# RWKV block between two products with a gated sum of adapters

A Trainium2 kernel in raw Bass, and a series of changes to it. Each change is traced through the code, then its result is given.

The kernel first builds one weight and one bias from `K` selected adapters. DMAs fill `sel` and `bias_sel`; the vector engine sums the gated adapters 2 to 7 into `ffn_sum`, the tensor engine adds adapters 0 and 1 and centres the result in `pair[1]`, and the scalar engine copies it to `ffn_t` and the bias to `bias_bc`. Each batch then passes through a first adapter product, time mixing with scans on the vector engine, channel mixing and a second adapter product before its store. The matmul results share four PSUM pairs of two banks, and `take` makes the tensor engine wait until the previous user that it recorded for a bank has been emptied. Every engine runs its own instruction stream, and explicit semaphore counts are all that orders the streams.

## The inputs

The reference program's inputs, by name, type and shape:

~~~text
L0_attn_x: float32 [8, 512, 256]
L0_attn_ln1_g: float32 [256]
L0_attn_ln1_b: float32 [256]
L0_attn_ln2_g: float32 [256]
L0_attn_ln2_b: float32 [256]
L0_attn_time_decay: float32 [256]
L0_attn_time_first: float32 [256]
L0_attn_tm_k: float32 [1, 1, 256]
L0_attn_tm_v: float32 [1, 1, 256]
L0_attn_tm_r: float32 [1, 1, 256]
L0_attn_Wk: float32 [256, 256]
L0_attn_Wv: float32 [256, 256]
L0_attn_Wr: float32 [256, 256]
L0_attn_Wo: float32 [256, 256]
L0_attn_cm_k: float32 [1, 1, 256]
L0_attn_cm_r: float32 [1, 1, 256]
L0_attn_Wck: float32 [1024, 256]
L0_attn_Wcr: float32 [256, 256]
L0_attn_Wcv: float32 [256, 1024]
L0_ffn_W: float32 [32, 256, 256]
L0_ffn_b: float32 [32, 256]
L0_ffn_ids: int32 [8]
L0_ffn_weights: float32 [8]
~~~

## The kernel

This version passes the check below. Parts that the changes do not touch are left out, as marked.

~~~python
import math
from contextlib import ExitStack
import concourse.bass as bass
from concourse import mybir
ALU = mybir.AluOpType
ACT = mybir.ActivationFunctionType
F32 = mybir.dt.float32
F32R = mybir.dt.float32r
P = 128
EPS = 1e-5
NEG = -1e38
BOUND = 40.0
VECTORS = ["ln1_g", "ln1_b", "ln2_g", "ln2_b", "time_decay", "time_first", "tm_k", "tm_v", "tm_r", "cm_k", "cm_r"]
def build(nc, x, xt, ffn_w, ffn_b, ids, gates, vectors, wk, wv, wr, wo, wcr, wck, wcv, out):
    B, T, C = x.shape
    HID = wck.shape[1]
    K = ids.shape[0]
    N_ADAPTERS = ffn_w.shape[0]
    CH = C // P
    NT = T // P
    HB = HID // P
    BANKS = 2
    TB = NT // BANKS
    PAD = T + 1
    X1 = 3
    XS = 3
    ROOT = C ** -0.5
    ON_ACT = 1
    ON_PE = 2
    SUMS_X1 = 2
    SUMS_X2 = B - 2
    LAST = B - 1
    LAST_PARTS = ((0, 1), (2,), (3,))
    EARLY = range(2, B)
    with ExitStack() as ctx:
        place = {}
        def sb(name, shape, dt=F32):
            tile = ctx.enter_context(nc.sbuf_tensor(name, shape, dt))
            place[name] = nc.sbuf_base - 4 * math.prod(shape[1:])
            return tile
        def in_place_of(other, name, shape):
            return nc.alloc_sbuf_tensor_at(name, shape, F32R, offset=place[other])
        def sem(name):
            return ctx.enter_context(nc.semaphore(name))
# ... lines 45 to 48 left out
        V = {n: vec[:, i, :] for i, n in enumerate(VECTORS)}
        MIXES = ("cm_k", "cm_r")
# ... lines 51 to 95 left out
        def by_channels(tile):
            return tile.rearrange("p t c -> p (t c)").rearrange("p (h t) -> p h t", h=CH)
        def by_tokens(tile):
            return tile.rearrange("p h t -> p (h t)").rearrange("p (t c) -> p t c", t=NT)
# ... lines 100 to 132 left out
        pair = [ctx.enter_context(nc.psum_tensor(f"pair{i}", [P, 2, T], F32)) for i in range(4)]
# ... lines 134 to 150 left out
            sem(n) for n in ("rboth_done", "negm_done", "shift1_done", "means_done", "vars_done", "both_done"))
        lowered_done, var_done = ({k: sem(f"{n}_{k}") for k in ("x1", "x2")} for n in ("lowered_done", "var_done"))
        xb_first, xb_done, x1_done, normed1, xa0_done, xa2_done, normeda, xs_done, x2_done, x3_done = (
            sem(n) for n in ("xb_first", "xb_done", "x1_done", "normed1", "xa0_done", "xa2_done", "normeda", "xs_done", "x2_done", "x3_done"))
        x2b_parts = [sem(f"x2b_done_{i}") for i in range(len(LAST_PARTS))]
        thc_done, kvs_done, y1s_done = sem("thc_done"), sem("kvs_done"), sem("y1s_done")
        y1_ps, y2_ps, o_ps, r_ps, kp_ps, vp_ps, cr_ps, kk_ps, kv_ps = (
            sem(n) for n in ("y1_ps", "y2_ps", "o_ps", "r_ps", "kp_ps", "vp_ps", "cr_ps", "kk_ps", "kv_ps"))
        turned1, turneda, turned2 = sem("turned1"), sem("turneda"), sem("turned2")
        x2t_hi_done, x2t_lo_done, s_ffn_lo = (sem(n) for n in ("x2t_hi_done", "x2t_lo_done", "s_ffn_lo"))
        h1_done, h2_done, d1_done = sem("h1_done"), sem("h2_done"), sem("d1_done")
        past_done = {m: sem(f"past_done_{m}") for m in MIXES}
        xk_done, xv_done, scaled_done, xr_done, xck_done, xcr_done = (
            sem(n) for n in ("xk_done", "xv_done", "scaled_done", "xr_done", "xck_done", "xcr_done"))
        xck_hi_done, xck_lo_done = sem("xck_hi_done"), sem("xck_lo_done")
        xcr_hi_done, xcr_lo_done, s_wcr_hi, s_wcr_lo = (sem(n) for n in ("xcr_hi_done", "xcr_lo_done", "s_wcr_hi", "s_wcr_lo"))
        kk_hi_done, kk_lo_done, s_wcv_lo = (sem(n) for n in ("kk_hi_done", "kk_lo_done", "s_wcv_lo"))
        relu_done, sq_done, thr_done = sem("relu_done"), sem("sq_done"), sem("thr_done")
        xv_hi_done, xv_lo_done, s_wv_hi, s_wv_lo = (sem(n) for n in ("xv_hi_done", "xv_lo_done", "s_wv_hi", "s_wv_lo"))
        pp_done, q_done, rect, low_done, held_done, eb_done, e_done = (
            sem(n) for n in ("pp_done", "q_done", "rect", "low_done", "held_done", "eb_done", "e_done"))
        bb_done, ev_done, aa_done, t1_done, den_done = (
            sem(n) for n in ("bb_done", "ev_done", "aa_done", "t1_done", "den_done"))
        ln_done, r0_done, dr0_done, rec_done, num_done, gated_done, rwkv_done = (
            sem(n) for n in ("ln_done", "r0_done", "dr0_done", "rec_done", "num_done", "gated_done", "rwkv_done"))
        def has(b):
            return 0 <= b < B
        def tok_dram(a, b):
            return a[b, :, :].rearrange("(t p) c -> p t c", p=P)
        def tok_bank(tile, i):
            return tile[:, i * TB:(i + 1) * TB, :]
        def bank3(bank):
            return bank.rearrange("p (t c) -> p t c", t=TB)
        PAIR = {"turn_x1": 2, "turn_x2": 3, "y1": 2, "y2": 2, "k": 2, "v": 3, "r": 0, "cr": 1, "kv": 3, "o": 0, "turn_xa": 1}
        PAIR_BUT = {("y1", 1): 1, ("y1", 2): 0, ("y1", 3): 1, ("y1", 5): 3, ("y1", 7): 3, ("turn_x2", LAST): 2}
        def pair_of(stage, b):
            return PAIR_BUT.get((stage, b), PAIR[stage])
        def bank_of(stage, b, i):
            return pair[pair_of(stage, b)][:, i, :]
        def key_pair(n):
            return 0 if n < HB // 2 else 1
        def key_bank(n):
            return pair[key_pair(n)][:, n % 2, :]
        LAST_KV = ((3, 0), (3, 1), (0, 0))
        LAST_Y2 = ((1, 0), (1, 1), (0, 1))
        def last_bank(banks, j):
            p, i = banks[j]
            return pair[p][:, i, 0:len(LAST_PARTS[j]) * C]
        def some_tiles(tile, j):
            return tile[:, LAST_PARTS[j][0]:LAST_PARTS[j][-1] + 1, :]
        def some_columns(j):
            return slice(LAST_PARTS[j][0] * P, (LAST_PARTS[j][-1] + 1) * P)
        def by_tiles(bank, j):
            return bank.rearrange("p (t c) -> p t c", t=len(LAST_PARTS[j]))
        def load_adapters(queue, numbers, biases_alone=(), biases=True):
            queue.wait_ge(s_ids, 16)
            held = {}
            def number(k):
                held[k] = queue.value_load(ids_row[0:1, k:k + 1], min_val=0, max_val=N_ADAPTERS - 1)
            for k in numbers:
                number(k)
                queue.dma_start(sel[:, k, :, :], ffn_w[held[k], :, :].rearrange("(h p) o -> p h o", p=P)).then_inc(s_sel[k], 16)
            if not biases:
                return
            for k in biases_alone:
                number(k)
            for k in (*numbers, *biases_alone):
                queue.dma_start(bias_sel[k:k + 1, :], ffn_b[held[k], :].rearrange("(a c) -> a c", a=1)).then_inc(s_bias_sel, 16)
        block = ctx.enter_context(nc.Block())
        @block.sync
        def _(sp):
            def load_x(b):
                if not has(b):
                    return
                if b >= X1:
                    sp.wait_ge(xs_done, BANKS * (b - X1 + 1))
                sp.dma_start(x1[b % X1][:, :, :], tok_dram(x, b)).then_inc(x_loaded[b % X1], 16)
            def load_xt(b):
                if not has(b):
                    return
                if b >= B - 2:
                    sp.wait_ge(y1_ps, 2 * (B - 1 - b) + 2)
                sp.dma_start(xt_of[b][:, :, :], xt[b, :, :].rearrange("(h p) t -> p h t", p=P)).then_inc(xt_loaded[b], 16)
            def store(b):
                if not has(b):
                    return
                for i in range(BANKS):
                    sp.wait_ge(x3_done, 2 * b + i + 1)
                    sp.dma_start(tok_bank(tok_dram(out, b), i), tok_bank(xs[b % XS], i)).then_inc(stored[b % XS], 16)
            def load_weight(n, dst, src):
                sp.dma_start(dst, src.rearrange("(h p) o -> p h o", p=P)).then_inc(s_wload[n], 16)
            sp.dma_start(ids_row[:, :], ids.rearrange("(a k) -> a k", a=1)).then_inc(s_ids, 16)
            load_adapters(sp, (0, 2, 4), (6,))
            load_x(0)
            load_xt(0)
            load_x(1)
            load_xt(1)
            load_weight("wk", wk_sb[:, :, :], wk)
            load_weight("wv", wv_sb[:, :, :], wv)
            load_xt(2)
            load_weight("wr", wr_sb[:, :, :], wr)
            load_weight("wo", wo_sb[:, :, :], wo)
            load_weight("wck", wck_raw, wck)
            load_xt(3)
            load_xt(4)
            load_xt(5)
            load_weight("wcr", wcr_raw, wcr)
            load_weight("wcv", wcv_sb[:, :, :], wcv)
            load_x(2)
            load_xt(7)
            load_xt(6)
            for e in range(B):
                load_x(e + 3)
                store(e - 1)
            for j in range(len(LAST_PARTS)):
                sp.wait_ge(x3_done, 2 * LAST + j + 1)
                sp.dma_start(some_tiles(tok_dram(out, LAST), j), some_tiles(xs[LAST % XS], j)).then_inc(stored[LAST % XS], 16)
            for i in range(XS):
                sp.wait_ge(stored[i], 16 * sum(len(LAST_PARTS) if b == LAST else BANKS for b in range(i, B, XS)))
        @block.tensor
        def _(pe):
            emptied = {}
            def take(p, i, signal, count):
                if (p, i) in emptied:
                    pe.wait_ge(*emptied[p, i])
                emptied[p, i] = (signal, count)
            def warm(p, n):
                for _ in range(n):
                    nc.tensor.matmul(pair[p][:, 0, 0:P], ident[:, :], ident[:, :], start=True, stop=True)
# ... lines 280 to 287 left out
            def to_tokens(stage, src, w, signal, b, filled, first=0):
                for i in range(BANKS):
                    take(pair_of(stage, b), i, signal, 2 * (b - first) + i + 1)
                    for t in range(TB):
                        tok = (i * TB + t) * P
                        for h in range(CH):
                            last = nc.tensor.matmul(bank_of(stage, b, i)[:, t * C:(t + 1) * C], src[:, h, tok:tok + P], w[:, h, :],
                                                    start=h == 0, stop=h == CH - 1)
                    last.then_inc(filled, 1)
# ... lines 297 to 306 left out
                    for t in range(TB):
                        last = three_passes(bank_of("y2", b, i)[:, t * C:(t + 1) * C], i * TB + t, x2t_hi, x2t_lo, ffn_hi, ffn_lo)
                    last.then_inc(y2_ps, 1)
            def to_channels(bank, src, w, o):
                for h in range(CH):
                    last = nc.tensor.matmul(bank, w[:, h, o * P:(o + 1) * P], src[:, h, :], start=h == 0, stop=h == CH - 1)
                return last
            def ffn_setup():
                pe.wait_ge(s_const, 4)
                warm(3, 16)
                pe.wait_ge(s_gated_centre, 1)
                for k in range(ON_PE):
                    pe.wait_ge(s_sel[k], 16)
                    for a in range(CH):
                        for h in range(CH):
                            nc.tensor.matmul(pair[1][:, a, 0:C], gated_centre[k][a != h], sel[:, k, h, :], start=k == 0 and h == 0, stop=False)
                warm(3, 8)
                pe.wait_ge(s_ffn_acc, K - ON_PE)
                for a in range(CH):
                    for h in range(CH):
                        last = nc.tensor.matmul(pair[1][:, a, 0:C], (centre_own if a == h else centre_other)[:, :], ffn_sum[:, h, :],
                                                start=False, stop=h == CH - 1)
                last.then_inc(s_ffn_ps, 1)
                pe.wait_ge(s_gate_rows, 1)
                pe.wait_ge(s_bias_sel, 16 * K)
                nc.tensor.matmul(pair[0][:, 0, 0:C], gate_rows[:, :], bias_sel[:, :], start=True, stop=True).then_inc(s_bias_ps, 1)
            def first_product(f):
                if f == 0:
                    pe.wait_ge(s_ffn, 1)
                pe.wait_ge(xt_loaded[f], 16)
                if f == EARLY[0]:
                    pe.wait_ge(s_bias, 1)
                if f in EARLY:
                    to_tokens("y1", xt_of[f], ffn_t, y1s_done, f, y1_ps, first=EARLY[0])
                else:
                    to_tokens("y1", xt_of[f], ffn_t, x1_done, f, y1_ps)
            def turn_x1(f):
                turn("turn_x1", normed, h1_done, f, normed1, turned1)
            def front(name, f, src, w, ready, signal, filled):
                if f == 0:
                    pe.wait_ge(s_wload["w" + name], 16)
# ... lines 348 to 352 left out
            def front_k(f):
                front("k", f, xk, wk_sb, xk_done, q_done, kp_ps)
# ... lines 355 to 372 left out
            def front_r(f):
                if f == 0:
                    pe.wait_ge(s_bias, 1)
                front("r", f, xr, wr_sb, xr_done, thr_done, r_ps)
            def output_product(f):
                if f == 0:
                    pe.wait_ge(s_wo, 1)
                pe.wait_ge(rwkv_done, 2 * f + 2)
                to_tokens("o", rwkv, wo_sb, xa2_done, f, o_ps)
            def turn_xa(f):
                turn("turn_xa", normed, h2_done, f, normeda, turneda)
            def channel_keys(e, numbers):
                if e == 0:
                    pe.wait_ge(s_wck_lo, CH)
# ... lines 387 to 398 left out
            def channel_gate(e):
                if e == 0:
                    pe.wait_ge(s_wcr_lo, 1)
                pe.wait_ge(xcr_lo_done, 2 * e + 2)
                for i in range(BANKS):
                    take(pair_of("cr", e), i, thc_done, 2 * e + i + 1)
                    for t in range(TB):
                        last = three_passes(bank_of("cr", e, i)[:, t * C:(t + 1) * C], i * TB + t, xcr_hi, xcr_lo, wcr_hi, wcr_lo)
                    last.then_inc(cr_ps, 1)
            def channel_values(e, t, part=range(HB)):
                i, tok = t // TB, t * P
                if t == 0 and e == 0:
                    pe.wait_ge(s_wcv, 1)
                if t % TB == 0 and 0 in part:
                    take(PAIR["kv"], i, kvs_done, 2 * e + i + 1)
# ... lines 414 to 420 left out
            def turn_x2(e):
                turn("turn_x2", xs[e % XS], x2t_lo_done, e, x2_done, turned2)
            def last_values(j, t, part):
# ... lines 424 to 430 left out
                for n in part:
# ... lines 432 to 436 left out
                    if t == 0:
                        pe.wait_ge(kk_lo_done, n + 1)
                    last = nc.tensor.matmul(dst, kk_lo[:, n, tok], high, start=False, stop=n == HB - 1)
                if t == LAST_PARTS[j][-1] and HB - 1 in part:
                    last.then_inc(kv_ps, 1)
            def last_turn(j):
# ... lines 443 to 445 left out
                else:
                    pe.wait_ge(x2t_lo_done, 2 * LAST + j)
                pe.wait_ge(x2_done, 2 * LAST + j + 1)
                for h in range(CH):
# ... lines 450 to 452 left out
            def last_second(j):
                pe.wait_ge(x2t_lo_done, 2 * LAST + j + 1)
                p, i = LAST_Y2[j]
                take(p, i, x3_done, 2 * LAST + j + 1)
# ... lines 457 to 459 left out
            def second_product(e):
                if e == 0:
                    pe.wait_ge(s_ffn_lo, 1)
                pe.wait_ge(x2t_lo_done, 2 * e + 2)
                second_tokens(e)
            ffn_setup()
# ... lines 466 to 517 left out
            last_turn(1)
            last_values(2, 3, range(HB // 2, HB))
            last_second(1)
            last_turn(2)
            last_second(2)
        @block.scalar
        def _(act):
            act.dma_start(gates_bc[:, :], gates.rearrange("(a k) -> a k", a=1).broadcast_to([P, K])).then_inc(s_gates, 16)
            act.dma_start(gate_col[:, :], gates.rearrange("(k a) -> k a", a=1)).then_inc(s_small, 16)
            load_adapters(act, (1, 3, 5), (7,))
            act.dma_start(vec[:, :, :], vectors).then_inc(s_vec, 16)
            act.wait_ge(s_vec, 16)
            nc.scalar.activation(growth[:, :], V["time_decay"], ACT.Exp).then_inc(s_growth, 1)
            def setup_first():
                act.wait_ge(s_ffn_ps, 1)
                nc.scalar.activation(ffn_t[:, :, :], pair[1][:, :, 0:C], ACT.Copy).then_inc(s_ffn, 1)
                act.wait_ge(s_bias_ps, 1)
                nc.scalar.activation(bias_bc[:, :], pair[0][:, 0, 0:C], ACT.Copy).then_inc(s_bias, 1)
            def setup_second():
                act.wait_ge(s_ffn, 1)
                nc.scalar.activation(ffn_hi[:, :, :], ffn_t[:, :, :], ACT.Copy).then_inc(s_ffn, 1)
            def setup_wo():
                act.wait_ge(s_wload["wo"], 16)
                nc.scalar.activation(wo_sb[:, :, :], wo_sb[:, :, :], ACT.Copy, scale=0.5).then_inc(s_wo, 1)
            def setup_wv():
                act.wait_ge(s_wload["wv"], 16)
                nc.scalar.activation(wv_hi[:, :, :], wv_sb[:, :, :], ACT.Copy).then_inc(s_wv_hi, 1)
            def value_input_high(f):
                for h in range(CH):
                    act.wait_ge(xv_done, 2 * f + h + 1)
                    if h == 0:
                        act.wait_ge(gated_done, 2 * (f - 1) + 2)
                    nc.scalar.activation(xv_hi[:, h, :], xv[:, h, :], ACT.Copy).then_inc(xv_hi_done, 1)
            def setup_wcv():
                act.wait_ge(s_wload["wcv"], 16)
                nc.scalar.activation(wcv_sb[:, :, :], wcv_sb[:, :, :], ACT.Copy, scale=0.5).then_inc(s_wcv, 1)
            def stats_x(b):
                act.wait_ge(x_loaded[b % X1], 16 * (b // X1 + 1))
                act.wait_ge(rstd_done["x"], b)
                if b > 1:
                    act.wait_ge(gated_done, 2 * (b - 2) + 2)
                for t in range(NT):
                    nc.scalar.activation(thr.rearrange("p h t -> p (h t)")[:, t * C:(t + 1) * C], x1[b % X1][:, t, :], ACT.Identity, scale=-ROOT / C,
                                         accum_out=mean_x[:, t:t + 1]).then_inc(means_done, 1)
                for t in range(NT):
                    act.wait_ge(means_done, NT * (b - ON_ACT) + t + 1)
                    last = nc.scalar.activation(e_v[:, t // TB, t % TB * C:(t % TB + 1) * C], x1[b % X1][:, t, :], ACT.Square, scale=ROOT, bias=mean_x[:, t:t + 1],
                                                accum_out=var_x[:, t:t + 1])
                last.then_inc(vars_done, 1)
# ... lines 567 to 572 left out
            def squares_x1(b):
                for t in range(NT):
                    row_squares("x1", x1[b % X1], b - SUMS_X1, t, b - 1)
            def squares_x2(e, tiles):
                for t in tiles:
                    row_squares("x2", xs[e % XS], e, t, e + 1)
            def keep_first(b):
                for i in range(BANKS):
                    act.wait_ge(y1_ps, 2 * b + (BANKS if b >= B - 2 else i + 1))
                    nc.scalar.activation(tok_bank(y1s[b], i), bank3(bank_of("y1", b, i)), ACT.Copy).then_inc(y1s_done, 1)
            def h1_of(f):
                for h in range(CH):
# ... lines 585 to 602 left out
            def setup_wck():
                act.wait_ge(s_wload["wck"], 16)
                nc.scalar.activation(wck_hi[:, :, :], wck_raw, ACT.Copy).then_inc(s_wck_hi, 1)
            def past_ck(f):
                act.wait_ge(kp_ps, 2 * f + 2)
                past_of("cm_k", f, xck, (xck_lo_done, 2 * f))
            def key_input_high(f):
                for h in range(CH):
                    act.wait_ge(xck_done, 2 * f + h + 1)
                    if f > 0 and h == 0:
                        act.wait_ge(kk_ps, HB * f)
                    nc.scalar.activation(xck_hi[:, h, :], xck[:, h, :], ACT.Copy).then_inc(xck_hi_done, 1)
            def past_cr(f):
                past_of("cm_r", f, xcr, (cr_ps, 2 * f))
            def setup_wcr():
                act.wait_ge(s_wload["wcr"], 16)
                nc.scalar.activation(wcr_hi[:, :, :], wcr_raw, ACT.Copy).then_inc(s_wcr_hi, 1)
            def gate_input_high(f):
                for h in range(CH):
                    act.wait_ge(xcr_done, 2 * f + h + 1)
                    if f > 0 and h == 0:
                        act.wait_ge(cr_ps, 2 * f)
                    nc.scalar.activation(xcr_hi[:, h, :], xcr[:, h, :], ACT.Copy).then_inc(xcr_hi_done, 1)
            def residual_of(f):
                act.wait_ge(shift1_done, f + 1)
# ... lines 628 to 634 left out
            def key_relu(e, n):
                if n == 0:
                    act.wait_ge(*((kv_ps, 2 * (e - 1) + 2) if e > 0 else (s_wck_lo, CH)))
                if e == 0 and n == HB - 1:
                    act.wait_ge(s_wcr_lo, 1)
                act.wait_ge(kk_ps, HB * e + n + 1)
                nc.scalar.activation(kk[:, n, :], key_bank(n), ACT.Relu).then_inc(relu_done, 1)
            def key_square(e, n):
                act.wait_ge(relu_done, HB * e + n + 1)
                nc.scalar.activation(kk[:, n, :], kk[:, n, :], ACT.Square).then_inc(sq_done, 1)
            def last_key_parts(n):
                act.wait_ge(relu_done, HB * LAST + n + 1)
                nc.scalar.activation(kk_hi[:, n, :], kk[:, n, :], ACT.Square).then_inc(kk_hi_done, 1)
                key_square(LAST, n)
            def last_weight_high():
                act.wait_ge(s_wcv, 1)
                act.wait_ge(xs_done, BANKS * LAST)
                for i in range(2):
                    last = nc.scalar.activation(wcv_hi[i][:, :, :], wcv_sb[:, i * HB // 2:(i + 1) * HB // 2, :], ACT.Copy)
                last.then_inc(s_wcv, 1)
            def channel_gate(e):
                if e > 0:
                    act.wait_ge(x2_done, 2 * (e - 1) + 2)
                for i in range(BANKS):
                    act.wait_ge(cr_ps, 2 * e + i + 1)
                    nc.scalar.activation(tok_bank(thc, i), bank3(bank_of("cr", e, i)), ACT.Tanh, scale=0.5).then_inc(thc_done, 1)
            def rough_reciprocal(f):
                act.preload_act_table_set("natural_log_exp_and_others")
                for h in range(CH):
# ... lines 664 to 668 left out
            def x2t_of(e):
                for h in range(CH):
                    act.wait_ge(turned2, 2 * e + h + 1)
                    if e > 0 and h == 0:
                        act.wait_ge(y2_ps, 2 * e)
                    nc.scalar.activation(x2t_hi[:, h, :], bank_of("turn_x2", e, h), ACT.Copy).then_inc(x2t_hi_done, 1)
            def last_high(j):
                act.wait_ge(turned2, 2 * LAST + j + 1)
                if j == 0:
                    act.wait_ge(y2_ps, 2 * LAST)
                nc.scalar.activation(x2t_hi[:, :, some_columns(j)], pair[pair_of("turn_x2", LAST)][:, :, some_columns(j)], ACT.Copy).then_inc(x2t_hi_done, 1)
            def time_gate(f):
                act.wait_ge(vp_ps, 2 * f + 2)
                for h in range(CH):
                    act.wait_ge(r_ps, 2 * f + h + 1)
                    nc.scalar.activation(thr[:, h, :], bank_of("r", f, h), ACT.Tanh, scale=0.5).then_inc(thr_done, 1)
            def scaled_difference(f):
                for c in range(CH):
                    act.wait_ge(xk_done, 2 * f + c + 1)
                    act.wait_ge(xv_done, 2 * f + c + 1)
                    nc.scalar.activation(xr[:, c, :], xr[:, c, :], ACT.Identity, scale=V["tm_r"][:, c:c + 1]).then_inc(scaled_done, 1)
            def state_exponentials(f, h):
# ... lines 691 to 697 left out
                if h == CH - 1:
                    act.wait_ge(low_done, f + 1)
                nc.scalar.activation(eb_s[:, h, 0:T], eb_s[:, h, 0:T], ACT.Exp, scale=-1.0 if h < CH - 1 else 1.0).then_inc(eb_done, 1)
            def token_exponential(f, h):
                act.wait_ge(held_done, 2 * f + h + 1)
                nc.scalar.activation(e_v[:, h, 0:T], e_v[:, h, 0:T], ACT.Exp, scale=-1.0, bias=V["time_first"][:, h:h + 1]).then_inc(e_done, 1)
# ... lines 704 to 803 left out
        def _(dve):
            def tile_stats(kind, tile, t):
                return nc.vector.bn_stats(bn[kind][:, t, :], tile[:, t, :])
# ... lines 807 to 819 left out
            def stats_x(b):
                dve.wait_ge(x_loaded[b % X1], 16 * (b // X1 + 1))
                for t in range(NT):
                    last = tile_stats("x", x1[b % X1], t)
                last.then_inc(bn_done["x"], 1)
                aggregate("x", b)
            def ffn_weights():
                dve.wait_ge(s_gates, 16)
                nc.vector.tensor_scalar(gates_bc[:, :], gates_bc[:, :], 0.5, None, ALU.mult).then_inc(s_gates, 1)
                dve.wait_ge(s_small, 16)
                dve.wait_ge(s_const, 2)
                nc.vector.tensor_scalar(gate_rows[:, :], gate_rows[:, :], gate_col[:, 0:1], 0.5, ALU.mult, ALU.mult).then_inc(s_gate_rows, 1)
                dve.wait_ge(s_gates, 17)
                dve.wait_ge(s_const, 4)
                for k in range(ON_PE):
                    for i, centre in enumerate((centre_own, centre_other)):
                        last = nc.vector.tensor_scalar(gated_centre[k][i], centre[:, :], gates_bc[:, k:k + 1], None, ALU.mult)
                last.then_inc(s_gated_centre, 1)
                for k in range(ON_PE, K):
                    dve.wait_ge(s_sel[k], 16)
                    g = gates_bc[:, k:k + 1]
                    if k == ON_PE:
                        nc.vector.tensor_scalar(ffn_sum[:, :, :], sel[:, k, :, :], g, None, ALU.mult).then_inc(s_ffn_acc, 1)
                    else:
                        dve.wait_ge(s_ffn_acc, k - ON_PE)
                        nc.vector.scalar_tensor_tensor(ffn_sum[:, :, :], sel[:, k, :, :], g, ffn_sum[:, :, :], ALU.mult, ALU.add).then_inc(s_ffn_acc, 1)
                dve.wait_ge(s_growth, 1)
                nc.vector.tensor_scalar(decay[:, :], growth[:, :], -1.0, None, ALU.mult).then_inc(s_decay, 1)
                nc.vector.tensor_scalar(lowest[:, :], V["time_first"], -BOUND, None, ALU.add).then_inc(s_decay, 1)
            def pads():
                dve.wait_ge(s_ffn_ps, 1)
                nc.vector.memset(pp[:, :, 0:1], NEG)
                nc.vector.memset(aa[:, :, 0:1], 0.0)
                nc.vector.memset(bb[:, :, 0:1], 0.0).then_inc(s_pads, 1)
            def add_first(b, part=range(BANKS)):
                tile = x1[b % X1]
                dve.wait_ge(rstd_done["x"], b + 1)
                if b == 0:
                    dve.wait_ge(xb_first, 1)
                for i in part:
                    if b > 0:
                        dve.wait_ge(xb_done, BANKS * (b - 1) + i + 1)
                    if b in EARLY:
                        dve.wait_ge(y1s_done, 2 * (b - EARLY[0]) + i + 1)
                        product = tok_bank(y1s[b], i)
                    else:
                        dve.wait_ge(y1_ps, 2 * b + i + 1)
                        product = bank3(bank_of("y1", b, i))
                    for t in range(i * TB, (i + 1) * TB):
                        last = nc.vector.scalar_tensor_tensor(tile[:, t, :], product[:, t % TB, :], rstd_x[b % 2][:, t:t + 1], tile[:, t, :], ALU.mult, ALU.add,
                                                              accum_out=sums["x1"][:, t:t + 1] if b >= SUMS_X1 else None)
                    last.then_inc(x1_done, 1)
            def stats_x1(b, part=range(BANKS)):
                for i in part:
                    dve.wait_ge(x1_done, 2 * b + i + 1)
                    for t in range(i * TB, (i + 1) * TB):
                        last = tile_stats("x1", x1[b % X1], t)
                if BANKS - 1 in part:
                    last.then_inc(bn_done["x1"], 1)
                    if b > 0:
                        dve.wait_ge(shift1_done, b)
                    aggregate("x1", b)
# ... lines 882 to 908 left out
            def wkv_exponents(f):
                for h in range(CH):
                    dve.wait_ge(kp_ps, 2 * f + h + 1)
                    nc.vector.tensor_tensor_scan(pp[:, h, 1:PAD], decay[:, h:h + 1].to_broadcast([P, T]), bank_of("k", f, h),
                                                 NEG, ALU.add, ALU.max).then_inc(pp_done, 1)
                    dve.wait_ge(pp_done, 2 * f + h + 1)
                    nc.vector.tensor_tensor(q[:, h, 0:T], pp[:, h, 0:T], bank_of("k", f, h), ALU.subtract).then_inc(q_done, 1)
            def wkv_states(f):
                for h in range(CH):
                    dve.wait_ge(eb_done, 2 * f + h + 1)
                    nc.vector.tensor_tensor_scan(bb[:, h, 1:PAD], eb_s[:, h, 0:T], eb_v[:, h, 0:T], 0.0, ALU.mult, ALU.add).then_inc(bb_done, 1)
                    dve.wait_ge(vp_ps, 2 * f + h + 1)
                    nc.vector.tensor_tensor(ev[:, h, 0:T], eb_v[:, h, 0:T], bank_of("v", f, h), ALU.mult).then_inc(ev_done, 1)
            def wkv_denominator(f):
                for h in range(CH):
                    dve.wait_ge(e_done, 2 * f + h + 1)
                    dve.wait_ge(bb_done, 2 * f + h + 1)
                    nc.vector.tensor_tensor(den[:, h, :], e_v[:, h, 0:T], bb[:, h, 0:T], ALU.add).then_inc(den_done, 1)
            def wkv_sums(f):
                for h in range(CH):
                    dve.wait_ge(ev_done, 2 * f + h + 1)
                    nc.vector.tensor_tensor_scan(aa[:, h, 1:PAD], eb_s[:, h, 0:T], ev[:, h, 0:T], 0.0, ALU.mult, ALU.add).then_inc(aa_done, 1)
            def wkv_numerator(f):
                for h in range(CH):
                    nc.vector.tensor_tensor(q[:, h, 0:T], e_v[:, h, 0:T], bank_of("v", f, h), ALU.mult).then_inc(t1_done, 1)
                for h in range(CH):
                    dve.wait_ge(aa_done, 2 * f + h + 1)
                    dve.wait_ge(t1_done, 2 * f + h + 1)
                    nc.vector.tensor_tensor(q[:, h, 0:T], q[:, h, 0:T], aa[:, h, 0:T], ALU.add).then_inc(num_done, 1)
            def wkv_quotient(f):
                for h in range(CH):
                    dve.wait_ge(r0_done, 2 * f + h + 1)
                    nc.vector.tensor_tensor(eb_s[:, h, 0:T], den[:, h, :], eb_v[:, h, 0:T], ALU.mult).then_inc(dr0_done, 1)
                for h in range(CH):
                    dve.wait_ge(dr0_done, 2 * f + h + 1)
                    nc.vector.scalar_tensor_tensor(eb_s[:, h, 0:T], eb_s[:, h, 0:T], 2.0, eb_v[:, h, 0:T], ALU.subtract, ALU.mult,
                                                   reverse0=True).then_inc(rec_done, 1)
            def wkv_gated(f):
                for h in range(CH):
# ... lines 948 to 973 left out
                        last.then_inc(normeda, 1)
            def channel_mix(m, dst, f, done):
                for c in range(CH):
                    dve.wait_ge(past_done[m], 2 * f + c + 1)
                    nc.vector.scalar_tensor_tensor(dst[:, c, :], h2[:, c, 1:PAD], V[m][:, c:c + 1], dst[:, c, :], ALU.mult, ALU.add).then_inc(done, 1)
            def key_weight_rest(h):
                dve.wait_ge(s_wck_hi, 1)
                nc.vector.tensor_tensor(wck_lo[:, h, :], wck_raw[:, h, :], wck_hi[:, h, :].bitcast(F32), ALU.subtract).then_inc(s_wck_lo, 1)
            def second_weight_rest():
                dve.wait_ge(s_ffn, 2)
                dve.wait_ge(y1_ps, BANKS * B)
                nc.vector.tensor_tensor(ffn_lo[:, :, :], ffn_t[:, :, :], ffn_hi[:, :, :].bitcast(F32), ALU.subtract).then_inc(s_ffn_lo, 1)
            def second_rest(e):
                for h in range(CH):
                    dve.wait_ge(x2t_hi_done, 2 * e + h + 1)
                    nc.vector.tensor_tensor(x2t_lo[:, h, :], bank_of("turn_x2", e, h), x2t_hi[:, h, :].bitcast(F32), ALU.subtract).then_inc(x2t_lo_done, 1)
            def last_rest(j):
                dve.wait_ge(x2t_hi_done, 2 * LAST + j + 1)
                nc.vector.tensor_tensor(x2t_lo[:, :, some_columns(j)], pair[pair_of("turn_x2", LAST)][:, :, some_columns(j)],
                                        x2t_hi[:, :, some_columns(j)].bitcast(F32), ALU.subtract).then_inc(x2t_lo_done, 1)
            def mix_ck(f):
                channel_mix("cm_k", xck, f, xck_done)
# ... lines 996 to 1001 left out
            def value_weight_rest():
                dve.wait_ge(s_wv_hi, 1)
                dve.wait_ge(vp_ps, CH)
                nc.vector.tensor_tensor(wv_lo[:, :, :], wv_sb[:, :, :], wv_hi[:, :, :].bitcast(F32), ALU.subtract).then_inc(s_wv_lo, 1)
            def value_input_rest(f):
                for h in range(CH):
                    dve.wait_ge(xv_hi_done, 2 * (f - 1) + h + 1)
                    nc.vector.tensor_tensor(xv_lo[:, h, :], xv[:, h, :], xv_hi[:, h, :].bitcast(F32), ALU.subtract).then_inc(xv_lo_done, 1)
            def gate_weight_rest():
                dve.wait_ge(s_wcr_hi, 1)
                nc.vector.tensor_tensor(wcr_lo[:, :, :], wcr_raw, wcr_hi[:, :, :].bitcast(F32), ALU.subtract).then_inc(s_wcr_lo, 1)
            def gate_input_rest(f):
                for h in range(CH):
                    dve.wait_ge(xcr_hi_done, 2 * f + h + 1)
                    nc.vector.tensor_tensor(xcr_lo[:, h, :], xcr[:, h, :], xcr_hi[:, h, :].bitcast(F32), ALU.subtract).then_inc(xcr_lo_done, 1)
            def mix_cr(f):
                channel_mix("cm_r", xcr, f, xcr_done)
# ... lines 1019 to 1049 left out
                dve.wait_ge(x2_done, 2 * LAST + j + 1)
                for t in LAST_PARTS[j]:
                    last = tile_stats("x2", xs[LAST % XS], t)
                last.then_inc(bn_done["x2"], 1)
                aggregate("x2", LAST, LAST_PARTS[j], j)
            def last_bias(j):
                nc.vector.tensor_tensor(some_tiles(x2b, j), some_tiles(xs[LAST % XS], j),
                                        bias_bc[:, :].rearrange("p (a c) -> p a c", a=1).broadcast_to([P, len(LAST_PARTS[j]), C]), ALU.add).then_inc(x2b_parts[j], 1)
            def last_weight_rest():
                dve.wait_ge(s_wcv, 2)
                for i in range(2):
                    some = slice(i * HB // 2, (i + 1) * HB // 2)
                    last = nc.vector.tensor_tensor(wcv_lo[:, some, :], wcv_sb[:, some, :], wcv_hi[i][:, :, :].bitcast(F32), ALU.subtract)
                last.then_inc(s_wcv_lo, 1)
            def last_key_rest(n):
                dve.wait_ge(kk_hi_done, n + 1)
                dve.wait_ge(sq_done, HB * LAST + n + 1)
                nc.vector.tensor_tensor(kk_lo[:, n, :], kk[:, n, :], kk_hi[:, n, :].bitcast(F32), ALU.subtract).then_inc(kk_lo_done, 1)
            def add_second(e, i):
                dve.wait_ge(rstd_done["x2"], e + 1)
# ... lines 1070 to 1075 left out
            def last_add(j):
                dve.wait_ge(rstd_done["x2"], LAST + j + 1)
                dve.wait_ge(x2b_parts[j], LAST + 1 if j < BANKS else 1)
                dve.wait_ge(y2_ps, 2 * LAST + j + 1)
                for t in LAST_PARTS[j]:
                    last = nc.vector.scalar_tensor_tensor(xs[LAST % XS][:, t, :], by_tiles(last_bank(LAST_Y2, j), j)[:, t - LAST_PARTS[j][0], :], rstd["x2"][:, t:t + 1],
                                                          x2b[:, t, :], ALU.mult, ALU.add)
                last.then_inc(x3_done, 1)
            def bias_to_first():
                dve.wait_ge(s_bias, 1)
                nc.vector.tensor_tensor(x1[0][:, :, :], x1[0][:, :, :],
                                        bias_bc[:, :].rearrange("p (a c) -> p a c", a=1).broadcast_to([P, NT, C]), ALU.add).then_inc(xb_first, 1)
            ffn_weights()
            stats_x(0)
            bias_to_first()
            pads()
            add_first(0, (0,))
            stats_x1(0, (0,))
            add_first(0, (1,))
            stats_x1(0, (1,))
            norm_first(0)
            add_first(1)
            mixes(0)
            dve.wait_ge(s_pads, 1)
            dve.wait_ge(s_decay, 2)
            wkv_exponents(0)
# ... lines 1102 to 1187 left out
        def _(pool):
            nc.gpsimd.memset(ident[:, :], 0.0).then_inc(s_const, 1)
            nc.gpsimd.memset(gate_rows[:, :], 1.0).then_inc(s_const, 1)
            nc.gpsimd.memset(centre_other[:, :], -1.0 / C)
            pool.wait_ge(s_const, 1)
            nc.gpsimd.affine_select(out=ident[:, :], in_=ident[:, :], compare_op=ALU.not_equal, fill=1.0, base=0,
                                    pattern=[[-1, P]], channel_multiplier=1).then_inc(s_const, 1)
            pool.wait_ge(s_const, 3)
            nc.gpsimd.tensor_tensor(centre_own[:, :], ident[:, :], centre_other[:, :], ALU.add).then_inc(s_const, 1)
            nc.gpsimd.memset(nhalf[:, :], -0.5).then_inc(s_const, 1)
            nc.gpsimd.memset(h1[:, :, 0:1], 0.0).then_inc(s_const, 1)
            pool.wait_ge(s_const, 6)
            load_adapters(pool, (6, 7), biases=False)
            def inverse_root(dst, src, power, done):
                nc.gpsimd.tensor_tensor(dst, src, power, ALU.pow).then_inc(done, 1)
            def inverse_std(kind, b):
                pool.wait_ge(vare_done[kind], b + 1)
                dst = rstd_x[b % 2] if kind == "x" else rstd[kind]
                inverse_root(dst[:, :], vare[kind][:, :], nhalf[:, :], rstd_done[kind])
            def lower(kind, i, done, count):
                pool.wait_ge(done, count)
                nc.gpsimd.tensor_scalar(lowered[kind][:, :], sums[kind][:, :], -ROOT / C, None, ALU.mult).then_inc(lowered_done[kind], 1)
            def add_eps(kind, i):
                pool.wait_ge(var_done[kind], NT * (i + 1))
                nc.gpsimd.tensor_scalar(vare[kind][:, :], var_of[kind][:, :], EPS, None, ALU.add).then_inc(vare_done[kind], 1)
# ... lines 1213 to 1234 left out
            def add_bias(dst, tile, tiles, done):
                nc.gpsimd.tensor_tensor(dst, tile, bias_bc[:, :].rearrange("p (a c) -> p a c", a=1).broadcast_to([P, tiles, C]), ALU.add).then_inc(done, 1)
# ... lines 1237 to 1243 left out
            def bias_to_x(b, i):
                pool.wait_ge(rstd_done["x"], b + 1)
                add_bias(tok_bank(x1[b % X1], i), tok_bank(x1[b % X1], i), TB, xb_done)
# ... lines 1247 to 1251 left out
            def mix_r(f):
                for c in range(CH):
                    pool.wait_ge(scaled_done, 2 * f + c + 1)
                    nc.gpsimd.tensor_tensor(xr[:, c, :], xr[:, c, :], h1[:, c, 0:T], ALU.add).then_inc(xr_done, 1)
# ... lines 1256 to 1273 left out
            inverse_x(1)
            pool.wait_ge(s_bias, 1)
            bias_to_x(1, 0)
            bias_to_x(1, 1)
# ... lines 1278 to 1325 left out
_INS = ["x", "xt", "ffn_w", "ffn_b", "ids", "gates", "vectors", "wk", "wv", "wr", "wo", "wcr", "wck", "wcv"]
def kernel(**inputs):
# ... lines 1328 to 1331 left out
    def given(name):
        return _np.asarray(inputs[name])
    def turned(name):
        return given(name).T
# ... lines 1336 to 1348 left out
    for name in _INS:
        a = _np.ascontiguousarray(laid[name])
        arrays[f"in_{name}_dram"] = a
        args.append(nc.dram_tensor(f"in_{name}_dram", a.shape, _mybir.dt.from_np(a.dtype), kind="ExternalInput").ap())
    shape = laid["x"].shape
    args.append(nc.dram_tensor("out_0_dram", shape, _mybir.dt.from_np(_np.dtype("float32")), kind="ExternalOutput").ap())
# ... lines 1355 to 1358 left out
~~~

## The check

Each version is built for the chip and then run in the instruction-level simulator with its race detector on. The run must end, and the outputs must be finite and agree with the reference within bounds. A version can fail by a data race (a PSUM bank conflict among them), a semaphore race, a deadlock, NaN or inf, wrong values, a read of memory that it has not written, or a refusal by the build. The simulator fills memory that was never written with NaN and refuses most reads of bytes that still belong to an earlier tile.

## Change 1, to the kernel above

~~~diff
--- before.py
+++ after.py
@@ -157,7 +157,7 @@
         y1_ps, y2_ps, o_ps, r_ps, kp_ps, vp_ps, cr_ps, kk_ps, kv_ps = (
             sem(n) for n in ("y1_ps", "y2_ps", "o_ps", "r_ps", "kp_ps", "vp_ps", "cr_ps", "kk_ps", "kv_ps"))
         turned1, turneda, turned2 = sem("turned1"), sem("turneda"), sem("turned2")
-        x2t_hi_done, x2t_lo_done, s_ffn_lo = (sem(n) for n in ("x2t_hi_done", "x2t_lo_done", "s_ffn_lo"))
+        x2t_hi_done, x2t_lo_done, s_ffn_hi, s_ffn_lo = (sem(n) for n in ("x2t_hi_done", "x2t_lo_done", "s_ffn_hi", "s_ffn_lo"))
         h1_done, h2_done, d1_done = sem("h1_done"), sem("h2_done"), sem("d1_done")
         past_done = {m: sem(f"past_done_{m}") for m in MIXES}
         xk_done, xv_done, scaled_done, xr_done, xck_done, xcr_done = (
@@ -202,19 +202,13 @@
             return slice(LAST_PARTS[j][0] * P, (LAST_PARTS[j][-1] + 1) * P)
         def by_tiles(bank, j):
             return bank.rearrange("p (t c) -> p t c", t=len(LAST_PARTS[j]))
-        def load_adapters(queue, numbers, biases_alone=(), biases=True):
+        def load_adapters(queue, numbers):
             queue.wait_ge(s_ids, 16)
             held = {}
-            def number(k):
+            for k in numbers:
                 held[k] = queue.value_load(ids_row[0:1, k:k + 1], min_val=0, max_val=N_ADAPTERS - 1)
+                queue.dma_start(sel[:, k, :, :], ffn_w[held[k], :, :].rearrange("(h p) o -> p h o", p=P)).then_inc(s_sel[k], 16)
             for k in numbers:
-                number(k)
-                queue.dma_start(sel[:, k, :, :], ffn_w[held[k], :, :].rearrange("(h p) o -> p h o", p=P)).then_inc(s_sel[k], 16)
-            if not biases:
-                return
-            for k in biases_alone:
-                number(k)
-            for k in (*numbers, *biases_alone):
                 queue.dma_start(bias_sel[k:k + 1, :], ffn_b[held[k], :].rearrange("(a c) -> a c", a=1)).then_inc(s_bias_sel, 16)
         block = ctx.enter_context(nc.Block())
         @block.sync
@@ -240,7 +234,7 @@
             def load_weight(n, dst, src):
                 sp.dma_start(dst, src.rearrange("(h p) o -> p h o", p=P)).then_inc(s_wload[n], 16)
             sp.dma_start(ids_row[:, :], ids.rearrange("(a k) -> a k", a=1)).then_inc(s_ids, 16)
-            load_adapters(sp, (0, 2, 4), (6,))
+            load_adapters(sp, range(0, K, 2))
             load_x(0)
             load_xt(0)
             load_x(1)
@@ -524,7 +518,7 @@
         def _(act):
             act.dma_start(gates_bc[:, :], gates.rearrange("(a k) -> a k", a=1).broadcast_to([P, K])).then_inc(s_gates, 16)
             act.dma_start(gate_col[:, :], gates.rearrange("(k a) -> k a", a=1)).then_inc(s_small, 16)
-            load_adapters(act, (1, 3, 5), (7,))
+            load_adapters(act, range(1, K, 2))
             act.dma_start(vec[:, :, :], vectors).then_inc(s_vec, 16)
             act.wait_ge(s_vec, 16)
             nc.scalar.activation(growth[:, :], V["time_decay"], ACT.Exp).then_inc(s_growth, 1)
@@ -1197,7 +1191,6 @@
             nc.gpsimd.memset(nhalf[:, :], -0.5).then_inc(s_const, 1)
             nc.gpsimd.memset(h1[:, :, 0:1], 0.0).then_inc(s_const, 1)
             pool.wait_ge(s_const, 6)
-            load_adapters(pool, (6, 7), biases=False)
             def inverse_root(dst, src, power, done):
                 nc.gpsimd.tensor_tensor(dst, src, power, ALU.pow).then_inc(done, 1)
             def inverse_std(kind, b):
~~~

The change drops the GpSimd queue's loads of adapters 6 and 7, has the sync and scalar queues load every even and odd adapter's weights and biases, and declares a semaphore `s_ffn_hi`. Two things are to be checked: whether each `s_sel[k]` and `s_bias_sel` still reach exactly the counts waited for, and whether no engine waits on `s_ffn_hi` without a matching increment.

The weight loop of `load_adapters` issues one load per number with `.then_inc(s_sel[k], 16)`, and the bias loop one per number with `.then_inc(s_bias_sel, 16)`. The kernel names adapters 0 to 7, so `K` is 8: `range(0, K, 2)` gives 0, 2, 4, 6 to the sync queue and `range(1, K, 2)` gives 1, 3, 5, 7 to the scalar queue. The lists are disjoint and the GpSimd call is gone, so each `sel[:, k, :, :]` is filled by one load and each `s_sel[k]` ends at the 16 that `ffn_setup` and `ffn_weights` wait for. Eight bias loads bring `s_bias_sel` to 128, which is `16 * K`. The Trainium skill, "DMA: Bandwidth & Descriptors", says that only the full count means all data landed, and this wait asks for the full count.

`s_ffn_hi` enters only in the declaration. `setup_first` and then `setup_second` still increment `s_ffn`, and `second_weight_rest` still waits for it at 2. The new semaphore stays at 0, and the diff gives no engine a wait on it.

Verdict: it passes the check.

Result: the version passed the check.

## Change 2, to the kernel above

~~~diff
--- before.py
+++ after.py
@@ -334,8 +334,6 @@
                 if f == 0:
                     pe.wait_ge(s_ffn, 1)
                 pe.wait_ge(xt_loaded[f], 16)
-                if f == EARLY[0]:
-                    pe.wait_ge(s_bias, 1)
                 if f in EARLY:
                     to_tokens("y1", xt_of[f], ffn_t, y1s_done, f, y1_ps, first=EARLY[0])
                 else:
@@ -524,7 +522,7 @@
         def _(act):
             act.dma_start(gates_bc[:, :], gates.rearrange("(a k) -> a k", a=1).broadcast_to([P, K])).then_inc(s_gates, 16)
             act.dma_start(gate_col[:, :], gates.rearrange("(k a) -> k a", a=1)).then_inc(s_small, 16)
-            load_adapters(act, (1, 3, 5), (7,))
+            load_adapters(act, range(1, K, 2))
             act.dma_start(vec[:, :, :], vectors).then_inc(s_vec, 16)
             act.wait_ge(s_vec, 16)
             nc.scalar.activation(growth[:, :], V["time_decay"], ACT.Exp).then_inc(s_growth, 1)
~~~

The change removes the tensor engine's wait on `s_bias` before the `y1` product of `EARLY[0]`, and has the scalar queue load the weights of all odd adapters. Two things are to be checked: whether the copy of `pair[0]` into `bias_bc` is ordered before that product writes the same bank, and whether `sel[:, 7, :, :]` is written once before the wait on `s_sel[7]` passes.

`PAIR_BUT` sends `("y1", 2)` to pair 0, so the product of `EARLY[0]` writes `pair[0][:, 0, :]`, the bank that `setup_first` copies into `bias_bc`. `s_ffn` at 1 comes from the activation before that copy, so the waits left in `first_product` no longer cover it; `front_r` still waits for `s_bias` at `f == 0`, for what follows it. Any gap left there opens only after `s_ffn`, which needs the finished adapter sum, so the loads are met first.

With `K` = 8, `range(1, K, 2)` is 1, 3, 5, 7, and the scalar queue now writes `sel[:, 7, :, :]` and adds 16 to `s_sel[7]`. `load_adapters(pool, (6, 7), biases=False)` still writes the same bytes and adds another 16. Neither waits on `s_sel[7]`, and the Trainium skill, "DMA: Bandwidth & Descriptors", states that nothing but a waited completion semaphore orders such DMAs. The second write is unordered against the first. On a chip, increments of both loads could also fill the 16 that `ffn_weights` waits for before either has landed.

Verdict: it fails with a data race.

Result: the version failed with a data race.

~~~text
RaceCondition: Single-core race (core 0)
WRITE(work) without proper synchronization with prior op WRITE(work) that updates s_sel_7 to 16, but this WRITE only waited on s_sel_7 >= 0. Both are SDMA packets (numbered per (queue, engine) ring, over the whole run, in the order their producers registered them): prior is packets on SWDGE queue 0 (qPoolDynamic) engines 0,1,2,3,4,5,6,7,8,9,10,11,12,13,14,15 (#1 on engine 0); current is packets on HWDGE queue of Activation (qActDynamicHW) engines 0,1,2,3,4,5,6,7,8,9,10,11,12,13,14,15 (#5 on engine 0): different DMA queues, and nothing but a waited semaphore orders packets across queues. Remedy [cut]
[cut]
~~~

## Change 3, on top of change 1

This one passes the check and is taken as given; a later change starts from it.

~~~diff
--- before.py
+++ after.py
@@ -157,7 +157,7 @@
         y1_ps, y2_ps, o_ps, r_ps, kp_ps, vp_ps, cr_ps, kk_ps, kv_ps = (
             sem(n) for n in ("y1_ps", "y2_ps", "o_ps", "r_ps", "kp_ps", "vp_ps", "cr_ps", "kk_ps", "kv_ps"))
         turned1, turneda, turned2 = sem("turned1"), sem("turneda"), sem("turned2")
-        x2t_hi_done, x2t_lo_done, s_ffn_hi, s_ffn_lo = (sem(n) for n in ("x2t_hi_done", "x2t_lo_done", "s_ffn_hi", "s_ffn_lo"))
+        x2t_hi_done, x2t_lo_done, s_ffn_lo = (sem(n) for n in ("x2t_hi_done", "x2t_lo_done", "s_ffn_lo"))
         h1_done, h2_done, d1_done = sem("h1_done"), sem("h2_done"), sem("d1_done")
         past_done = {m: sem(f"past_done_{m}") for m in MIXES}
         xk_done, xv_done, scaled_done, xr_done, xck_done, xcr_done = (
~~~

## Change 4, on top of change 1

~~~diff
--- before.py
+++ after.py
@@ -164,7 +164,7 @@
             sem(n) for n in ("xk_done", "xv_done", "scaled_done", "xr_done", "xck_done", "xcr_done"))
         xck_hi_done, xck_lo_done = sem("xck_hi_done"), sem("xck_lo_done")
         xcr_hi_done, xcr_lo_done, s_wcr_hi, s_wcr_lo = (sem(n) for n in ("xcr_hi_done", "xcr_lo_done", "s_wcr_hi", "s_wcr_lo"))
-        kk_hi_done, kk_lo_done, s_wcv_lo = (sem(n) for n in ("kk_hi_done", "kk_lo_done", "s_wcv_lo"))
+        kk_hi_done, kk_lo_done, s_wcv_hi, s_wcv_lo = (sem(n) for n in ("kk_hi_done", "kk_lo_done", "s_wcv_hi", "s_wcv_lo"))
         relu_done, sq_done, thr_done = sem("relu_done"), sem("sq_done"), sem("thr_done")
         xv_hi_done, xv_lo_done, s_wv_hi, s_wv_lo = (sem(n) for n in ("xv_hi_done", "xv_lo_done", "s_wv_hi", "s_wv_lo"))
         pp_done, q_done, rect, low_done, held_done, eb_done, e_done = (
@@ -529,7 +529,7 @@
                 nc.scalar.activation(bias_bc[:, :], pair[0][:, 0, 0:C], ACT.Copy).then_inc(s_bias, 1)
             def setup_second():
                 act.wait_ge(s_ffn, 1)
-                nc.scalar.activation(ffn_hi[:, :, :], ffn_t[:, :, :], ACT.Copy).then_inc(s_ffn, 1)
+                nc.scalar.activation(ffn_hi[:, :, :], ffn_t[:, :, :], ACT.Copy).then_inc(s_ffn_hi, 1)
             def setup_wo():
                 act.wait_ge(s_wload["wo"], 16)
                 nc.scalar.activation(wo_sb[:, :, :], wo_sb[:, :, :], ACT.Copy, scale=0.5).then_inc(s_wo, 1)
@@ -645,7 +645,7 @@
                 act.wait_ge(xs_done, BANKS * LAST)
                 for i in range(2):
                     last = nc.scalar.activation(wcv_hi[i][:, :, :], wcv_sb[:, i * HB // 2:(i + 1) * HB // 2, :], ACT.Copy)
-                last.then_inc(s_wcv, 1)
+                last.then_inc(s_wcv_hi, 1)
             def channel_gate(e):
                 if e > 0:
                     act.wait_ge(x2_done, 2 * (e - 1) + 2)
@@ -974,7 +974,7 @@
                 dve.wait_ge(s_wck_hi, 1)
                 nc.vector.tensor_tensor(wck_lo[:, h, :], wck_raw[:, h, :], wck_hi[:, h, :].bitcast(F32), ALU.subtract).then_inc(s_wck_lo, 1)
             def second_weight_rest():
-                dve.wait_ge(s_ffn, 2)
+                dve.wait_ge(s_ffn_hi, 1)
                 dve.wait_ge(y1_ps, BANKS * B)
                 nc.vector.tensor_tensor(ffn_lo[:, :, :], ffn_t[:, :, :], ffn_hi[:, :, :].bitcast(F32), ALU.subtract).then_inc(s_ffn_lo, 1)
             def second_rest(e):
@@ -1050,7 +1050,7 @@
                 nc.vector.tensor_tensor(some_tiles(x2b, j), some_tiles(xs[LAST % XS], j),
                                         bias_bc[:, :].rearrange("p (a c) -> p a c", a=1).broadcast_to([P, len(LAST_PARTS[j]), C]), ALU.add).then_inc(x2b_parts[j], 1)
             def last_weight_rest():
-                dve.wait_ge(s_wcv, 2)
+                dve.wait_ge(s_wcv_hi, 1)
                 for i in range(2):
                     some = slice(i * HB // 2, (i + 1) * HB // 2)
                     last = nc.vector.tensor_tensor(wcv_lo[:, some, :], wcv_sb[:, some, :], wcv_hi[i][:, :, :].bitcast(F32), ALU.subtract)
@@ -1082,7 +1082,6 @@
             ffn_weights()
             stats_x(0)
             bias_to_first()
-            pads()
             add_first(0, (0,))
             stats_x1(0, (0,))
             add_first(0, (1,))
~~~

The change signals `ffn_hi` and `wcv_hi` through `s_ffn_hi` and `s_wcv_hi`, and removes the vector engine's call to `pads`. Two things are to be checked: whether every wait on `s_ffn`, `s_wcv` and the two new semaphores has its increments, and whether `s_pads` reaches 1 and the first columns of `pp`, `aa` and `bb` are written before their use.

The `ffn_hi` copy brings `s_ffn_hi` to 1, and `second_weight_rest` waits for 1. The last `wcv_hi` copy brings `s_wcv_hi` to 1, and `last_weight_rest` waits for 1. `s_ffn` and `s_wcv` each keep one increment, from `setup_first` and `setup_wcv`, and the waits at 1 in `first_product`, `setup_second`, `channel_values` and `last_weight_high` are met.

`s_pads` gets its increment from the third memset in `pads`. The function stays defined, but the call between `bias_to_first()` and `add_first(0, (0,))` is gone, so the memsets are never issued and `s_pads` stays at 0. After `mixes(0)` the vector engine reaches `dve.wait_ge(s_pads, 1)` and stops.

`wkv_exponents(0)` stands behind that wait, so `pp_done` and `q_done` stay at 0. `front_k` names `q_done` as the signal for its product, so the tensor engine halts on it in turn. `wkv_states`, `wkv_quotient` and `last_add` lie further down the stopped stream, so `x3_done` cannot reach the counts of the final stores. The missing memsets of the first columns of `pp`, `aa` and `bb` are a second fault, but the readers of these columns are never reached. The kernel deadlocks.

Verdict: it deadlocks.

Result: the version deadlocked.

~~~text
DeadlockException: Deadlock detected!
simulate(): machine quiescent with 55 timeline(s) still parked — deadlock:
  core 0 I-161: parked on SemWait { wait: SyncWait { sync_type: semaphore, id: 183, ant_name: Some("xs_done"), wait_mode: sem_ge_imm, wait_value: Some(2), wait_reg: None }, receive_overhead_ns: 0 }
  core 0 I-2424: parked on SemWait { wait: SyncWait { sync_type: semaphore, id: 237, ant_name: Some("q_done"), wait_mode: sem_ge_imm, wait_value: Some(1), wait_reg: None }, receive_overhead_ns: 8 }
  core 0 I-2425: parked on DeviceAcquire { device: Engine { engine: Activation, component: WAIT_STAGE }, role: OTHER, parts: DeviceParts { mask: 65535, mode: 0 } }
  core 0 I-2427: parked on DeviceAcquire { device: Engine { engine: Activation, component: WAIT_STAGE }, role: OTHER, parts: DeviceParts { mask: 65535, mode: 0 } }
[cut]
~~~

## Change 5, on top of change 3

~~~diff
--- before.py
+++ after.py
@@ -307,23 +307,17 @@
                 return last
             def ffn_setup():
                 pe.wait_ge(s_const, 4)
-                warm(3, 16)
-                pe.wait_ge(s_gated_centre, 1)
-                for k in range(ON_PE):
-                    pe.wait_ge(s_sel[k], 16)
-                    for a in range(CH):
-                        for h in range(CH):
-                            nc.tensor.matmul(pair[1][:, a, 0:C], gated_centre[k][a != h], sel[:, k, h, :], start=k == 0 and h == 0, stop=False)
-                warm(3, 8)
-                pe.wait_ge(s_ffn_acc, K - ON_PE)
-                for a in range(CH):
-                    for h in range(CH):
-                        last = nc.tensor.matmul(pair[1][:, a, 0:C], (centre_own if a == h else centre_other)[:, :], ffn_sum[:, h, :],
-                                                start=False, stop=h == CH - 1)
-                last.then_inc(s_ffn_ps, 1)
+                warm(3, 40)
                 pe.wait_ge(s_gate_rows, 1)
                 pe.wait_ge(s_bias_sel, 16 * K)
                 nc.tensor.matmul(pair[0][:, 0, 0:C], gate_rows[:, :], bias_sel[:, :], start=True, stop=True).then_inc(s_bias_ps, 1)
+                pe.wait_ge(s_ffn_acc, K)
+                for a in range(CH):
+                    for h in range(CH):
+                        last = nc.tensor.matmul(pair[0][:, 1, a * C:(a + 1) * C], (centre_own if a == h else centre_other)[:, :], ffn_sum[:, h, :],
+                                                start=h == 0, stop=h == CH - 1)
+                last.then_inc(s_ffn_ps, 1)
+                warm(3, 2)
             def first_product(f):
                 if f == 0:
                     pe.wait_ge(s_ffn, 1)
~~~

The change rewrites `ffn_setup` to compute the bias product first, then the centred adapter product from `ffn_sum` alone into `pair[0][:, 1, :]`, after waiting for `s_ffn_acc` to reach `K`. Two things are to be checked: whether `ffn_weights` increments `s_ffn_acc` `K` times and sums all adapters into `ffn_sum`, and whether `setup_first` reads the product from the bank where it is written.

The adapter loop of `ffn_weights` is `for k in range(ON_PE, K)` with `ON_PE = 2`. Its first trip multiplies into `ffn_sum`, each later one adds, and every trip increments `s_ffn_acc` once. With `K` = 8 that is six trips, for adapters 2 to 7, so the count stops at 6 and adapters 0 and 1 are not in `ffn_sum`. The new `pe.wait_ge(s_ffn_acc, K)` asks for 8.

`setup_first` still copies `pair[1][:, :, 0:C]`, while the new matmuls write `pair[0][:, 1, a * C:(a + 1) * C]`. This second fault is not met, because the copy stands behind `act.wait_ge(s_ffn_ps, 1)`.

The tensor engine finishes the bias product and parks on `s_ffn_acc`, so `s_ffn_ps` stays at 0. The scalar engine parks in `setup_first`, whose bias copy comes after that wait, so `s_bias` stays at 0. The vector engine leaves `ffn_weights` with the count at 6 and parks in `bias_to_first` on `s_bias`. The first product, behind the tensor engine's wait, never raises `y1_ps`. The kernel deadlocks.

Verdict: it deadlocks.

Result: the version deadlocked.

~~~text
DeadlockException: Deadlock detected!
simulate(): machine quiescent with 38 timeline(s) still parked — deadlock:
  core 0 I-157: parked on SemWait { wait: SyncWait { sync_type: semaphore, id: 192, ant_name: Some("y1_ps"), wait_mode: sem_ge_imm, wait_value: Some(2), wait_reg: None }, receive_overhead_ns: 0 }
  core 0 I-2390: parked on SemWait { wait: SyncWait { sync_type: semaphore, id: 130, ant_name: Some("s_ffn_ps"), wait_mode: sem_ge_imm, wait_value: Some(1), wait_reg: None }, receive_overhead_ns: 8 }
  core 0 I-2392: parked on DeviceAcquire { device: Engine { engine: Activation, component: WAIT_STAGE }, role: OTHER, parts: DeviceParts { mask: 65535, mode: 0 } }
  core 0 I-2394: parked on DeviceAcquire { device: Engine { engine: Activation, component: WAIT_STAGE }, role: OTHER, parts: DeviceParts { mask: 65535, mode: 0 } }
[cut]
~~~
